# A change to a kernel

A Trainium2 kernel in raw Bass. Each change is traced through the code before it is run; then its result is given, and at the end why.

## The inputs

The reference program's inputs, by name, type and shape:

~~~text
x: float32 [2, 1024, 2048]
ctx_4096: float32 [2, 2048, 2048]
L0_xattn_x1_scale: float32 [1]
L0_xattn_x1_zp: float32 [1]
L0_xattn_x2_scale: float32 [1]
L0_xattn_x2_zp: float32 [1]
L0_ffn_weight_q3: int8 [131072, 12]
L0_ffn_weight_norm: float32 [131072, 1]
L0_ffn_bias: float32 [2048]
~~~

## The kernel

This version passes the check below. Parts that the changes do not touch are left out, as marked.

~~~python
import concourse.bass as bass
from concourse import mybir
from contextlib import ExitStack
P = 128
B, M, D = 2, 1024, 2048
N = 512
NC = D // N
T = D // P
RT = M // P
NT = B * RT
I = 4
G = NT // I
H1 = B * NC * RT // I
GROUP = 32
BYTES = D * 3 // 8
BP = BYTES // P
EPS = 1e-5
RSQRT_SEED = float(0x5F3759DF)
# ... lines 19 to 27 stand in the diff
    ALU = mybir.AluOpType
    ACT = mybir.ActivationFunctionType
    AX = mybir.AxisListType
    x_rows = x.rearrange("b m n -> (b m) n")
    out_rows = out.rearrange("b m n -> (b m) n")
    x1_rows = nc.dram_tensor("x1_scratch", [NT * P, D], fp32, kind="Internal").ap()
    stack = ExitStack()
    with stack:
        def sb(name, shape, dt):
            return stack.enter_context(nc.sbuf_tensor(name, shape, dt))
        def sem(name):
            return stack.enter_context(nc.semaphore(name))
        W = sb("W", [P, NC, 2, T, N], fp16)
        u2 = W[:, 1]
        def u1T_rows(b, r, half):
            rows_ = W[:, NC - 1 - b].rearrange("p a t n -> p (a t n)")
            if half is None:
# ... lines 45 to 54 stand in the diff
        x_q = quant[:, D:2 * D]
# ... lines 56 to 75 stand in the diff
        ident_f = sb("ident_f", [P, P], fp32)
# ... lines 77 to 83 stand in the diff
        bn_g = sb("bn_g", [P, I, NC * 6], fp32)
        mv_x = sb("mv_x", [P, 2, 2], fp32)
        mv_1 = sb("mv_1", [P, I, 2], fp32)
        small = sb("small", [P, 8, I], fp32)
        rowsum = sb("rowsum", [P, NT], fp32)
        rowadd = sb("rowadd", [P, NT], fp32)
        acc = [stack.enter_context(nc.psum_tensor(f"acc{i}", [P, N], fp32)) for i in range(I)]
        tpA = stack.enter_context(nc.psum_tensor("tpA", [P, 2 * N], fp16))
        tpB = stack.enter_context(nc.psum_tensor("tpB", [P, 2 * N], fp16))
# ... lines 93 to 106 stand in the diff
        ident_clear = sem("ident_clear")
        gmax_ready = sem("gmax_ready")
        drv_link = sem("drv_link")
        drv_ready = sem("drv_ready")
        amax_ready = sem("amax_ready")
        wscale_link = sem("wscale_link")
        ctx_rounded = sem("ctx_rounded")
        u2_ready = sem("u2_ready")
# ... lines 115 to 126 stand in the diff
        tile_done = sem("tile_done")
        stats_done = sem("stats_done")
        rowadd_link = sem("rowadd_link")
        ystat_link = sem("ystat_link")
        yh_ready = sem("yh_ready")
        y_ready = sem("y_ready")
        yl_ready = sem("yl_ready")
        yT_done = sem("yT_done")
        yT_ready = sem("yT_ready")
# ... lines 136 to 141 left out
        word_link = sem("word_link")
# ... lines 143 to 145 left out
        wl_ready = sem("wl_ready")
        block = stack.enter_context(nc.Block())
        def tiles_before(h, i):
            return I * h + i + 1
        @block.sync
# ... lines 151 to 167 stand in the diff
                    n, c = RT * (s // NC) + I * j + i, s % NC
                    src = x_rows[n * P:(n + 1) * P, c * N:(c + 1) * N]
                else:
                    g, c = (h - H1) // NC, (h - H1) % NC
                    src = x1_rows[(I * g + i) * P:(I * g + i + 1) * P, c * N:(c + 1) * N]
                if h > 0:
                    sp.wait_ge(stored[i], 16 * h)
                    if h <= H1:
                        sp.wait_ge(stats_done, tiles_before(h - 1, i))
                sp.dma_start(resid[:, i], src).then_inc(resid_loaded[i], 16)
            def load_ahead(h, i):
                if i == 0:
                    load_resid(h, 3)
                elif h + 1 < H1 + G * NC:
                    load_resid(h + 1, i - 1)
            def store_x1(h, i):
                s, j = h // 2, h % 2
# ... lines 185 to 197 stand in the diff
                else:
                    sp.wait_ge(code_link, 16 * c)
                sp.dma_start(bytes_in, wq_chunks[:, bass.ds(c * NC, NC), :]).then_inc(bytes_loaded, 16)
# ... lines 201 to 248 stand in the diff
                    sp.wait_ge(tile_done, h * I + (i + 1))
                    sp.dma_start(out_rows[bass.ds((g * I + i) * P, P), bass.ds(c * N, N)], resid[:, i]).then_inc(stored[i], 16)
# ... lines 251 to 254 left out
                    else:
                        n, cc, j, hh = g * I + (i - 1), c + 1, i - 1, h + 1
# ... lines 257 to 264 stand in the diff
            step2(0, NC - 1, True, False)
            with sp.Fori(1, G - 1) as g:
                with sp.Fori(0, NC - 1) as c:
# ... lines 268 to 275 left out
        def _(pool):
            pool.memset(ones_h[:, :], 1.0).then_inc(const_set, 1)
# ... lines 278 to 282 left out
                                   pattern=[[-1, P]], channel_multiplier=1).then_inc(const_set, 1)
            pool.wait_ge(amax_ready, 1)
# ... lines 285 to 310 stand in the diff
                    act.wait_ge(u1T_done, m * 2 + (a + 1))
# ... lines 312 to 320 stand in the diff
                act.wait_ge(wscale_link, 5)
                act.activation(scaled, psC[:, :], ACT.Copy, scale=wscale).then_inc(scaled_ready, 1)
                for w, (bank, half) in enumerate(((tpB, 0), (tpW, 1))):
                    act.activation(words[:, w].bitcast(fp32), bank[:, half * N:(half + 1) * N], ACT.Copy,
                                   scale=65536.0).then_inc(top_ready, 1)
            def weights_high(n, c, t, src):
                act.wait_ge(wf_ready, n + 1)
# ... lines 328 to 388 stand in the diff
                transposed_y(i, i, 0)
                transposed_y(i, i, 1)
            act.wait_ge(acc_ready, I * H1)
            def next_group(g):
                y_high(g + 1, 0)
                for i in range(I):
                    act.wait_ge(acc_ready, g * (I * NC) + (I * (H1 + NC - 1) + i + 1))
# ... lines 396 to 408 left out
        def _(dve):
            TS, TT, STT = nc.vector.tensor_scalar, nc.vector.tensor_tensor, nc.vector.scalar_tensor_tensor
            def rsqrt(n, signal, base):
                v, y, t = small[:, 0, 0:n], small[:, 1, 0:n], small[:, 2, 0:n]
                TS(y.bitcast(i32), v.bitcast(i32), -0.5, RSQRT_SEED, ALU.mult, ALU.add).then_inc(signal, 1)
                for k in range(NEWTON):
# ... lines 415 to 417 left out
                    STT(t, t, -0.5, v, ALU.mult, ALU.mult).then_inc(signal, 1)
                    dve.wait_ge(signal, base + (3 * k + 3))
                    STT(y, t, 1.5, y, ALU.add, ALU.mult).then_inc(signal, 1)
                dve.wait_ge(signal, base + (3 * NEWTON + 1))
            def x_stats(pair):
                base = pair * XL
# ... lines 424 to 432 stand in the diff
                for a in range(2):
                    last = nc.vector.bn_aggr(mv_x[:, a, :], bn_x[:, a].rearrange("p c k -> p (c k)"))
                last.then_inc(xstat_link, 1)
                dve.wait_ge(xstat_link, base + 2)
                TT(small[:, 0, 0:2], mv_x[:, :, 1], small[:, 4, 0:2], ALU.add).then_inc(xstat_link, 1)
                dve.wait_ge(xstat_link, base + 3)
                rsqrt(2, xstat_link, base + 3)
                TS(small[:, 5, 0:2], small[:, 1, 0:2], inv1, None, ALU.mult).then_inc(xstat_link, 1)
                dve.wait_ge(xstat_link, base + (5 + 3 * NEWTON))
                TT(small[:, 3, 0:2], mv_x[:, :, 0], small[:, 5, 0:2], ALU.mult).then_inc(xstat_link, 1)
                dve.wait_ge(xstat_link, base + (6 + 3 * NEWTON))
                TS(small[:, 6, 0:2], small[:, 3, 0:2], -1.0, par[:, 1:2], ALU.mult, ALU.add).then_inc(xstat_link, 1)
            def take_x(pair, slot):
                m = pair * 2 + slot
# ... lines 447 to 453 stand in the diff
                if s >= 2:
                    dve.wait_ge(acc_ready, RT * (s - 1))
# ... lines 456 to 463 stand in the diff
                   ALU.add).then_inc(col_link, 1)
# ... lines 465 to 479 stand in the diff
                nc.vector.bn_stats(bn_1[:, n, c, :], resid[:, i]).then_inc(stats_done, 1)
            def y_stats(g):
                base = g * YL
                if isinstance(g, int) and g == 0:
                    dve.wait_ge(stats_done, RT * NC)
                    dve.wait_ge(x_rounded, NT)
# ... lines 486 to 491 left out
                for i in range(I):
                    last = nc.vector.bn_aggr(mv_1[:, i, :], bn_g[:, i, :])
# ... lines 494 to 498 left out
                TT(small[:, 3, :], mv_1[:, :, 0], small[:, 1, :], ALU.mult).then_inc(ystat_link, 1)
                nc.vector.tensor_copy(small[:, 5, :], small[:, 1, :]).then_inc(ystat_link, 1)
                dve.wait_ge(ystat_link, base + (6 + 3 * NEWTON))
                TS(small[:, 6, :], small[:, 3, :], -1.0, None, ALU.mult).then_inc(ystat_link, 1)
                dve.wait_ge(ystat_link, base + YL)
# ... lines 504 to 514 stand in the diff
                    dve.wait_ge(normsT_done, c)
                nc.vector.tensor_copy(
                    norms_2[:, :, :].rearrange("p o (k two) -> p (o k) two", two=2),
                    norms_in[:, :, :].rearrange("p o k -> p (o k)").unsqueeze(2).to_broadcast(
                        [P, NC * D // GROUP, 2])).then_inc(norms2_ready, 1)
# ... lines 520 to 544 left out
            def weights_unit2(c, u):
# ... lines 546 to 549 left out
                for k in range(2):
                    last = TS(codes2[:, a, k], words[:, word], 3 * (t + k), 7, ALU.logical_shift_right, ALU.bitwise_and)
# ... lines 552 to 566 left out
            for c_, z_ in ((c1, par[:, 1:2]), (c2, par[:, 3:4])):
                link(TS(c_, z_, 0.0, 255.0, ALU.max, ALU.min))
                link(TS(c_, c_, ROUND, None, ALU.add))
                link(TS(c_, c_, ROUND, None, ALU.subtract))
            TT(d2, c2, par[:, 3:4], ALU.subtract)
# ... lines 572 to 640 stand in the diff
                else:
# ... lines 642 to 647 stand in the diff
                    TS(wexp.bitcast(i32), wexp.bitcast(i32), 0x7F800000, None, ALU.bitwise_and).then_inc(wscale_link, 1)
                    dve.wait_ge(wscale_link, 2)
                    nc.vector.reciprocal(wscale, wexp).then_inc(wscale_link, 1)
                    dve.wait_ge(wscale_link, 3)
# ... lines 652 to 658 stand in the diff
            def residual(h, i, n, c):
                dve.wait_ge(resid_loaded[i], h * 16 + 16)
# ... lines 661 to 667 stand in the diff
                h = g * NC + c + H1
# ... lines 669 to 708 left out
        def _(pe):
            def transpose_x(pair, slot):
                m = pair * 2 + slot
                pe.wait_ge(u1_ready, m + 1)
                for a in range(2):
                    if not (isinstance(m, int) and m == 0):
                        pe.wait_ge(u1T_ready, m * 2 + (a - 1))
                    for t in range(T // 2):
                        k = a * T // 2 + t
                        last = nc.tensor.transpose(tp[a][:, t * P:(t + 1) * P],
                                                   rows[:, slot, k * P:(k + 1) * P], ident_h[:, :])
                    last.then_inc(u1T_done, 1)
            def transpose_y(y):
# ... lines 722 to 732 stand in the diff
                pe.wait_ge(norms2_ready, c + 1)
                for o in range(NC):
                    last = nc.tensor.transpose(psC[:, o * P:(o + 1) * P], norms_2[:, o, :], ident_f[:, :])
                last.then_inc(normsT_done, 1)
                pe.wait_ge(bytesh_ready, c + 1)
                for k in range(BP):
                    bank, half = ((tpA, 0), (tpA, 1), (tpB, 0), (tpB, 1), (tpW, 0), (tpW, 1))[k]
                    for o in range(NC):
# ... lines 741 to 765 stand in the diff
                pe.wait_ge(tile_done, h * I + (i + 1 - I))
                for t in range(T):
                    yh, yl = yT[:, i, 0, t, :], yT[:, i, 1, t, :]
                    wh, wl = W[:, c, 0, t, :], W[:, c, 1, t, :]
                    nc.tensor.matmul(acc[i][:, :], yh, wh, start=(t == 0), stop=False)
                    nc.tensor.matmul(acc[i][:, :], yh, wl, start=False, stop=False)
# ... lines 772 to 804 stand in the diff
                    with pe.Fori(0, 2) as j:
                        step(j)
# ... lines 807 to 850 left out
~~~

## The check

Each version is built for the chip and then run in the instruction-level simulator with its race detector on. The run must end, and the outputs must be finite and agree with the reference within bounds. A version can fail by a data race, a semaphore race, a deadlock, NaN or inf, wrong values, a read of memory that it has not written, or a refusal by the build. The simulator fills memory that was never written with NaN and refuses most reads of bytes that still belong to an earlier tile.

## Change 1, to the kernel above

~~~diff
--- before.py
+++ after.py
@@ -19,9 +19,11 @@
 ROUND = 12582912.0
 NEWTON = 3
 XL = 7 + 3 * NEWTON
+COPIES = 32
 YL = 7 + 3 * NEWTON
 UNITS = T // 2
 WPREP = 3
+DVE_SUMS = WPREP + 1
 def build(nc, x, ctx, s1, z1, s2, z2, wq, wn, bias, out):
     fp32, fp16, i32, i16, u8 = (mybir.dt.float32, mybir.dt.float16, mybir.dt.int32,
                                 mybir.dt.int16, mybir.dt.uint8)
@@ -45,10 +47,10 @@
                 return rows_[:, bass.ds(r * D, D)]
             return rows_[:, bass.ds(r * D + half * (D // 2), D // 2)]
         yT = sb("yT", [P, I, 2, T, P], fp16)
-        loads = yT[:, :].rearrange("p i a t m -> p (i a t m)").bitcast(fp32).rearrange(
+        ctx_in = yT[:, :].rearrange("p i a t m -> p (i a t m)").bitcast(fp32).rearrange(
             "p (a n) -> p a n", a=4)
-        ctx_in = loads[:, 0:2]
-        x_in = loads[:, 2:4]
+        x_in = W[:, 0].rearrange("p a t n -> p (a t n)").bitcast(fp32).rearrange("p (a n) -> p a n", a=4)
+        y0_in = W[:, NC - 1].rearrange("p a t n -> p (a t n)").bitcast(fp32).rearrange("p (a n) -> p a n", a=I)
         full = sb("full", [P, D], fp32)
         quant = full[:, :].bitcast(i16)
         ctx_q = quant[:, 0:D]
@@ -56,20 +58,22 @@
         rows = sb("rows", [P, 2, D], fp16)
         resid = sb("resid", [P, I, N], fp32)
         misc = sb("misc", [P, D], fp32)
-        shift = misc[:, 0:N]
+        shift = misc[0:2 * COPIES, 0:N // 2].bitcast(fp16)
         colpart = misc[:, N:2 * N].bitcast(fp16).rearrange("p (j n) -> p j n", j=2)
         coltmp = misc[:, 2 * N:4 * N].bitcast(fp16).rearrange("p (j n) -> p j n", j=4)
-        words = sb("words", [P, 2, N], i32)
-        bytes_in = words[:, :].rearrange("p a n -> p (a n)").bitcast(u8)[:, 0:NC * BYTES].rearrange(
+        scratch = sb("scratch", [P, 5 * N], fp32)
+        words = scratch[:, 0:2 * N].bitcast(i32).rearrange("p (a n) -> p a n", a=2)
+        bytes_in = scratch[:, 0:2 * N].bitcast(u8)[:, 0:NC * BYTES].rearrange(
             "p (o k) -> p o k", o=NC)
-        norms_all = words[:, :].rearrange("p a n -> p (a n)").bitcast(fp32)
-        wtmp = sb("wtmp", [P, 3 * N], fp32)
+        norms_all = scratch[:, 0:2 * N]
+        wtmp = scratch[:, 2 * N:5 * N]
+        y_in = [full[:, :], scratch[:, 0:D]]
         wf = wtmp[:, 0:2 * N].rearrange("p (a n) -> p a n", a=2)
         codes = wf.bitcast(i32)
         wf2 = full[:, :].rearrange("p (b a n) -> p b a n", b=2, a=2)
         codes2 = rows[:, :].rearrange("p a n -> p (a n)").bitcast(i32).rearrange("p (b a n) -> p b a n", b=2, a=2)
         scaled = wtmp[:, 2 * N:3 * N]
-        bytes_h = wtmp[:, :].bitcast(fp16)[:, 0:NC * BYTES].rearrange("p (o k) -> p o k", o=NC)
+        bytes_h = wtmp.bitcast(fp16)[:, 0:NC * BYTES].rearrange("p (o k) -> p o k", o=NC)
         norms_in = norms_all[:, 3 * D // 8:D // 2].rearrange("p (o k) -> p o k", o=NC)
         norms_2 = sb("norms_2", [P, NC, P], fp32)
         ident_h = sb("ident_h", [P, P], fp16)
@@ -77,7 +81,7 @@
         ones_h = sb("ones_h", [P, P], fp16)
         par = sb("par", [P, 4], fp32)
         drv = sb("drv", [P, 16], fp32)
-        inv1, inv2, c1, c2, d1, d2, s12, s12d1, s12d2, kd1, amax, gmax, wexp, wscale = (
+        inv1, inv2, c1, c2, d1, d2, s12, d1c, s12d2, kd1, amax, gmax, wexp, wscale = (
             drv[:, n:n + 1] for n in range(14))
         bn_x = sb("bn_x", [P, 2, NC, 6], fp32)
         bn_1 = sb("bn_1", [P, NT, NC, 6], fp32)
@@ -93,14 +97,17 @@
         tp = [tpA, tpB]
         psC = stack.enter_context(nc.psum_tensor("psC", [P, N], fp32))
         tpW = stack.enter_context(nc.psum_tensor("tpW", [P, 2 * N], fp16))
+        tpy = [tpA[:, :], tpB[:, :], psC[:, :].bitcast(fp16), tpW[:, :]]
+        sums = tpW[:, 0:2 * NT].bitcast(fp32)
         par_loaded = sem("par_loaded")
         bias_loaded = sem("bias_loaded")
         normsall_loaded = sem("normsall_loaded")
-        ctx_loaded = [sem(f"ctx_loaded{j}") for j in range(2)]
-        x_loaded = [sem(f"x_loaded{j}") for j in range(2)]
+        ctx_loaded = [sem(f"ctx_loaded{j}") for j in range(4)]
+        x_loaded = [sem(f"x_loaded{j}") for j in range(4)]
         resid_loaded = [sem(f"resid_loaded{i}") for i in range(I)]
         stored = [sem(f"stored{i}") for i in range(I)]
-        x1_loaded = sem("x1_loaded")
+        y0_loaded = [sem(f"y0_loaded{i}") for i in range(I)]
+        x1_loaded = [sem(f"x1_loaded{j}") for j in range(2)]
         bytes_loaded = sem("bytes_loaded")
         norms_loaded = sem("norms_loaded")
         const_set = sem("const_set")
@@ -115,12 +122,14 @@
         col_link = sem("col_link")
         colpart_ready = sem("colpart_ready")
         colsum_done = sem("colsum_done")
+        shift_high = sem("shift_high")
         shift_ready = sem("shift_ready")
         xstat_link = sem("xstat_link")
         x_rounded = sem("x_rounded")
         u1_ready = sem("u1_ready")
         u1T_done = sem("u1T_done")
         u1T_ready = sem("u1T_ready")
+        rowsum_done = sem("rowsum_done")
         rowsum_ready = sem("rowsum_ready")
         acc_ready = sem("acc_ready")
         resid_ready = sem("resid_ready")
@@ -151,17 +160,6 @@
         def _(sp):
             for n, v in enumerate((s1, z1, s2, z2)):
                 sp.dma_start(par[:, n:n + 1], v.partition_broadcast(P)).then_inc(par_loaded, 16)
-            def load_ctx(v):
-                b, c, q = v // 16, v // 4 % NC, v % 4
-                if v >= 2:
-                    sp.wait_ge(ctx_rounded, v - 1)
-                src = ctx[b, q * 4 * P:(q + 1) * 4 * P, c * N:(c + 1) * N]
-                sp.dma_start(ctx_in[:, v % 2].rearrange("p (t n) -> p t n", t=4),
-                             src.rearrange("(t p) n -> p t n", p=P)).then_inc(ctx_loaded[v % 2], 16)
-            def load_x(m):
-                if m >= 2:
-                    sp.wait_ge(x_rounded, m - 1)
-                sp.dma_start(x_in[:, m % 2], x_rows[m * P:(m + 1) * P, :]).then_inc(x_loaded[m % 2], 16)
             def load_resid(h, i):
                 if h < H1:
                     s, j = h // 2, h % 2
@@ -185,13 +183,19 @@
                 n, c = RT * (s // NC) + I * j + i, s % NC
                 sp.wait_ge(tile_done, tiles_before(h, i))
                 sp.dma_start(x1_rows[n * P:(n + 1) * P, c * N:(c + 1) * N], resid[:, i]).then_inc(stored[i], 16)
-            def load_x1(y):
-                if isinstance(y, int) and y == 0:
-                    sp.wait_ge(u2_ready, 4 * B * NC)
-                    sp.wait_ge(rowsum_ready, NT)
-                else:
-                    sp.wait_ge(yl_ready, y)
-                sp.dma_start(full[:, :], x1_rows[bass.ds(y * P, P), :]).then_inc(x1_loaded, 16)
+            def load_y0(i):
+                if i == 0:
+                    sp.wait_ge(acc_ready, RT * NC)
+                    for n in range(I):
+                        sp.wait_ge(stored[n], 16 * RT)
+                sp.dma_start(y0_in[:, i], x1_rows[i * P:(i + 1) * P, :]).then_inc(y0_loaded[i], 16)
+            def load_x1(g, i):
+                y = g * I + i
+                if isinstance(g, int) and g == 1 and i < 2:
+                    sp.wait_ge(wl_ready, NC * UNITS)
+                else:
+                    sp.wait_ge(yl_ready, y - 1)
+                sp.dma_start(y_in[i % 2], x1_rows[bass.ds(y * P, P), :]).then_inc(x1_loaded[i % 2], 16)
             def load_weights(c):
                 if isinstance(c, int) and c == 0:
                     sp.wait_ge(amax_ready, 1)
@@ -201,48 +205,25 @@
                 sp.dma_start(norms_in[:, :, :], wn_chunks[:, bass.ds(c * NC, NC), :]).then_inc(norms_loaded, 16)
             wq_chunks = wq.rearrange("g b -> (g b)").rearrange("(o p k) -> p o k", p=P, k=BYTES // 4).bitcast(u8)
             wn_chunks = wn.rearrange("g b -> (g b)").rearrange("(o p k) -> p o k", p=P, k=D // GROUP)
-            load_x(0)
-            load_x(1)
-            for v in range(4):
-                load_ctx(v)
-            load_resid(0, 0)
-            load_x(2)
-            load_x(3)
-            load_resid(0, 1)
-            load_resid(0, 2)
-            load_ctx(4)
-            load_x(4)
-            load_x(5)
+            for i in range(3):
+                load_resid(0, i)
             sp.dma_start(norms_all.rearrange("p (o k) -> p o k", k=D // GROUP), wn_chunks).then_inc(normsall_loaded, 16)
             for h in range(H1):
                 if h == 3:
                     load_weights(0)
-                if h >= H1 - 2:
-                    for n in range(I):
-                        sp.wait_ge(stored[n], 16 * RT)
-                    load_x1(2 * (h - H1 + 2))
                 for i in range(I):
                     store_x1(h, i)
                     load_ahead(h, i)
-                    if i == 0 and h < H1 - 2:
-                        load_ctx(2 * h + 5)
-                    if i == 1 and h < 5:
-                        load_x(2 * h + 6)
-                    if i == 2 and h < H1 - 3:
-                        load_ctx(2 * h + 6)
-                    if i == 3 and h < 5:
-                        load_x(2 * h + 7)
-                    if i == 1 and h >= H1 - 2:
-                        load_x1(2 * (h - H1 + 2) + 1)
+                    if i == I - 1 and H1 - 2 - I <= h < H1 - 2:
+                        load_y0(h - (H1 - 2 - I))
             load_weights(1)
-            sp.wait_ge(shift_ready, B * NC)
-            sp.wait_ge(resid_ready, I * H1)
-            sp.wait_ge(colsum_done, B * NC)
+            sp.wait_ge(acc_ready, I * H1)
             sp.dma_start(misc[:, :], bias.partition_broadcast(P)).then_inc(bias_loaded, 16)
             def step2(g, c, last_c, last_g, weights=False):
                 h = g * NC + c + H1
                 if last_c and not last_g:
-                    load_x1(g * I + I)
+                    load_x1(g + 1, 0)
+                    load_x1(g + 1, 1)
                 for i in range(I):
                     if i == I - 1 and weights:
                         load_weights(c + 2)
@@ -257,8 +238,8 @@
                     if not (last_g and last_c and i > 0):
                         sp.wait_ge(stored[j], hh * 16)
                         sp.dma_start(resid[:, j], x1_rows[bass.ds(n * P, P), bass.ds(cc * N, N)]).then_inc(resid_loaded[j], 16)
-                    if last_c and not last_g and i < I - 1:
-                        load_x1(g * I + (I + i + 1))
+                    if last_c and not last_g and i < I - 2:
+                        load_x1(g + 1, i + 2)
             with sp.Fori(0, NC - 2) as c:
                 step2(0, c, False, False, True)
             step2(0, NC - 2, False, False)
@@ -285,26 +266,40 @@
             pool.partition_all_reduce(gmax, amax, P, bass.bass_isa.ReduceOp.max).then_inc(gmax_ready, 1)
         @block.scalar
         def _(act):
-            def round_ctx(vp, slot):
-                v = vp * 2 + slot
-                act.wait_ge(ctx_loaded[slot], vp * 16 + 16)
+            def load_ctx(v):
+                b, c, q = v // 16, v // 4 % NC, v % 4
+                load_ctx_at(v % 4 if v < 4 else v % 2, b * D + q * 4 * P, c * N)
+            def load_ctx_at(slot, row, col):
+                src = ctx_rows[bass.ds(row, 4 * P), bass.ds(col, N)]
+                act.dma_start(ctx_in[:, slot].rearrange("p (t n) -> p t n", t=4),
+                              src.rearrange("(t p) n -> p t n", p=P)).then_inc(ctx_loaded[slot], 16)
+            def x_slot(pair, a):
+                return 2 * (pair % 2) + a if isinstance(pair, int) and pair < 4 else a
+            def load_x(pair, a):
+                slot = x_slot(pair, a)
+                act.dma_start(x_in[:, slot], x_rows[bass.ds((pair * 2 + a) * P, P), :]).then_inc(x_loaded[slot], 16)
+            def round_ctx(vp, a):
+                v = vp * 2 + a
+                if isinstance(vp, int) and vp < 2:
+                    slot = v
+                    act.wait_ge(ctx_loaded[slot], 16)
+                else:
+                    slot = a
+                    act.wait_ge(ctx_loaded[slot], vp * 16)
                 if not (isinstance(v, int) and v == 0):
                     act.wait_ge(u2_ready, v)
                 act.activation(ctx_q, ctx_in[:, slot], ACT.Relu, bias=par[:, 3:4], scale=inv2).then_inc(ctx_rounded, 1)
-            def round_x(pair, slot):
-                m = pair * 2 + slot
-                act.wait_ge(x_loaded[slot], pair * 16 + 16)
+            def round_x(pair, a, load):
+                m, slot = pair * 2 + a, x_slot(pair, a)
+                act.wait_ge(x_loaded[slot], 16 * (pair // 2 + 1) if isinstance(pair, int) and pair < 4 else pair * 16 - 16)
                 act.wait_ge(xstat_link, pair * XL + XL)
                 if not (isinstance(m, int) and m == 0):
                     act.wait_ge(u1_ready, m)
-                    act.wait_ge(rowsum_ready, m)
-                act.activation(x_q, x_in[:, slot], ACT.Relu, bias=small[:, 6, slot:slot + 1],
-                               scale=small[:, 5, slot:slot + 1]).then_inc(x_rounded, 1)
-            def sum_x(pair, slot):
-                m = pair * 2 + slot
-                act.wait_ge(u1_ready, m + 1)
-                act.activation(x_q.bitcast(fp16), rows[:, slot], ACT.Copy,
-                               accum_out=rowsum[:, bass.ds(m, 1)]).then_inc(rowsum_ready, 1)
+                act.activation(x_q, x_in[:, slot], ACT.Relu, bias=small[:, 6, a:a + 1],
+                               scale=small[:, 5, a:a + 1]).then_inc(x_rounded, 1)
+                if load is not None:
+                    act.wait_ge(x_rounded, m + 1)
+                    load_x(load, a)
             def transposed_x(pair, slot, b):
                 m = pair * 2 + slot
                 for a in range(2):
@@ -312,9 +307,7 @@
                     act.activation(u1T_rows(b, m - RT * b, a), tp[a][:, :], ACT.Copy).then_inc(u1T_ready, 1)
             def shift_rows(s):
                 act.wait_ge(colsum_done, s + 1)
-                if s > 0:
-                    act.wait_ge(resid_ready, RT * s)
-                act.activation(shift, psC[:, :], ACT.Copy, scale=s12d1).then_inc(shift_ready, 1)
+                act.activation(shift, psC[0:2 * COPIES, :], ACT.Copy, scale=d1c[0:2 * COPIES]).then_inc(shift_high, 1)
             def weights_prep(c):
                 act.wait_ge(normsT_done, c + 1)
                 act.wait_ge(bytesT_done, c + 1)
@@ -328,61 +321,102 @@
                 act.activation(W[:, c, 0, bass.ds(t, 2), :], src, ACT.Copy).then_inc(wh_ready, 1)
             def y_high(g, i):
                 y = g * I + i
-                act.wait_ge(x1_loaded, y * 16 + 16)
+                if isinstance(g, int) and g == 0:
+                    src = y0_in[:, i]
+                    act.wait_ge(y0_loaded[i], 16)
+                else:
+                    src = y_in[i % 2]
+                    act.wait_ge(x1_loaded[i % 2], g * 32 + (16 * (i // 2) - 16))
                 act.wait_ge(ystat_link, g * YL + YL)
                 if not (isinstance(y, int) and y == 0):
                     act.wait_ge(yT_done, y * 4 - 2)
+                    act.wait_ge(yl_ready, y)
                 else:
                     act.wait_ge(u1T_done, 2 * NT)
-                act.activation(rows[:, 0], full[:, :], ACT.Identity, bias=small[:, 6, i:i + 1],
+                act.activation(rows[:, 0], src, ACT.Identity, bias=small[:, 6, i:i + 1],
                                scale=small[:, 5, i:i + 1]).then_inc(yh_ready, 1)
             def transposed_y(y, i, part):
                 for a in range(2):
                     act.wait_ge(yT_done, y * 4 + (2 * part + a + 1))
                     act.activation(yT[:, i, part, a * T // 2:(a + 1) * T // 2, :].rearrange("p t m -> p (t m)"),
-                                   tp[a][:, :], ACT.Copy).then_inc(yT_ready, 1)
+                                   tpy[2 * part + a], ACT.Copy).then_inc(yT_ready, 1)
+            ctx_rows = ctx.rearrange("b k n -> (b k) n")
+            for pair, v in ((0, 0), (1, 2)):
+                for a in range(2):
+                    load_x(pair, a)
+                for a in range(2):
+                    load_ctx(v + a)
+            def ctx_unit(v):
+                round_ctx(v // 2, v % 2)
+                nxt = v + 4 if v < 2 else v + 2
+                if v not in (2, 3):
+                    act.wait_ge(ctx_rounded, v + 1)
+                    load_ctx(nxt)
             act.wait_ge(drv_ready, 1)
-            def round_pair(pair):
-                round_x(pair, 0)
-                sum_x(pair, 0)
-                round_x(pair, 1)
-                sum_x(pair, 1)
-            round_pair(0)
-            round_ctx(0, 0)
+            ctx_unit(0)
+            round_x(0, 0, 2)
+            round_x(0, 1, 2)
+            ctx_unit(1)
             transposed_x(0, 0, 0)
             transposed_x(0, 1, 0)
-            round_ctx(0, 1)
-            round_ctx(1, 0)
-            round_ctx(1, 1)
+            ctx_unit(2)
+            round_x(1, 0, 3)
+            round_x(1, 1, 3)
+            ctx_unit(3)
             shift_rows(0)
-            round_pair(1)
             transposed_x(1, 0, 0)
             transposed_x(1, 1, 0)
-            for j in range(2):
-                round_ctx(j + 2, 0)
-                round_pair(j + 2)
-                transposed_x(j + 2, 0, 0)
-                transposed_x(j + 2, 1, 0)
-                round_ctx(j + 2, 1)
+            round_x(2, 0, 4)
+            round_x(2, 1, 4)
+            transposed_x(2, 0, 0)
+            transposed_x(2, 1, 0)
+            round_x(3, 0, None)
+            round_x(3, 1, None)
+            ctx_unit(4)
+            transposed_x(3, 0, 0)
+            transposed_x(3, 1, 0)
+            ctx_unit(5)
+            ctx_unit(6)
+            ctx_unit(7)
             for s in range(1, B * NC - 1):
                 if s == WPREP:
                     weights_prep(0)
                 shift_rows(s)
-                with act.Fori(0, 2) as j:
-                    round_ctx(j + (2 * s + 2), 0)
+                def step(j):
+                    h = j + 2 * s
+                    def ctx_step(a):
+                        round_ctx(h + 2, a)
+                        if isinstance(j, int):
+                            if h + 3 >= 2 * B * NC:
+                                return
+                            now = nxt = (h + 3) // 2
+                        else:
+                            now, nxt = s + 1, s + 2
+                        act.wait_ge(ctx_rounded, h * 2 + (a + 5))
+                        row = [b * D + q * 4 * P for b, q in ((now // NC, 2 + a), (nxt // NC, a))]
+                        col = [n % NC * N for n in (now, nxt)]
+                        load_ctx_at(a, j * (row[1] - row[0]) + row[0] if now != nxt else row[(h + 3) % 2 == 0],
+                                    j * (col[1] - col[0]) + col[0])
+                    ctx_step(0)
                     if s in (1, 2):
-                        round_x(j + (2 * s + 2), 0)
-                        sum_x(j + (2 * s + 2), 0)
-                    round_ctx(j + (2 * s + 2), 1)
+                        more = s == 1 or (isinstance(j, int) and j == 0)
+                        round_x(h + 2, 0, h + 3 if more else None)
+                    ctx_step(1)
                     if s in (1, 2):
-                        round_x(j + (2 * s + 2), 1)
-                        transposed_x(j + (2 * s + 2), 0, 1)
-                        sum_x(j + (2 * s + 2), 1)
-                        transposed_x(j + (2 * s + 2), 1, 1)
+                        round_x(h + 2, 1, h + 3 if more else None)
+                        transposed_x(h + 2, 0, 1)
+                        transposed_x(h + 2, 1, 1)
                     if s >= WPREP:
                         n = j + 2 * (s - WPREP)
                         weights_high(n, 0, n * 2, wf)
+                if s in (2, B * NC - 2):
+                    for j in range(2):
+                        step(j)
+                else:
+                    with act.Fori(0, 2) as j:
+                        step(j)
             shift_rows(B * NC - 1)
+            act.wait_ge(shift_ready, B * NC)
             act.wait_ge(ctx_rounded, 4 * B * NC)
             for i in range(I):
                 y_high(0, i)
@@ -424,9 +458,14 @@
                 if not (isinstance(pair, int) and pair == 0):
                     dve.wait_ge(x_rounded, pair * 2)
                 for a in range(2):
-                    dve.wait_ge(x_loaded[a], pair * 16 + 16)
+                    if isinstance(pair, int) and pair < 4:
+                        slot = 2 * (pair % 2) + a
+                        dve.wait_ge(x_loaded[slot], 16 * (pair // 2 + 1))
+                    else:
+                        slot = a
+                        dve.wait_ge(x_loaded[slot], pair * 16 - 16)
                     for c in range(NC):
-                        last = nc.vector.bn_stats(bn_x[:, a, c, :], x_in[:, a, c * N:(c + 1) * N])
+                        last = nc.vector.bn_stats(bn_x[:, a, c, :], x_in[:, slot, c * N:(c + 1) * N])
                 last.then_inc(xstat_link, 1)
                 dve.wait_ge(xstat_link, base + 1)
                 nc.vector.memset(small[:, 4, :], EPS)
@@ -447,7 +486,6 @@
                 dve.wait_ge(x_rounded, m + 1)
                 if not (isinstance(m, int) and m < 2):
                     dve.wait_ge(u1T_done, m * 2 - 2)
-                    dve.wait_ge(rowsum_ready, m - 1)
                 TS(rows[:, slot], x_q, 255.0, c1, ALU.min, ALU.subtract).then_inc(u1_ready, 1)
             def take_ctx(vp, slot, s, q):
                 dve.wait_ge(ctx_rounded, vp * 2 + (slot + 1))
@@ -456,8 +494,8 @@
                 TS(u2[:, s % 2, bass.ds(q * 4, 4), :], ctx_q.rearrange("p (t n) -> p t n", t=4),
                    255.0, c2, ALU.min, ALU.subtract).then_inc(u2_ready, 1)
             def sum_ctx(s, j):
-                n = j + 2 * s
-                dve.wait_ge(u2_ready, n * 2 + 2)
+                n = j + 2 * (s - DVE_SUMS)
+                dve.wait_ge(u2_ready, s * 4 + (j * 2 + 2))
                 if not (isinstance(n, int) and n == 0):
                     dve.wait_ge(colpart_ready, n)
                 TT(coltmp, u2[:, s % 2, bass.ds(j * 8, 4), :], u2[:, s % 2, bass.ds(j * 8 + 4, 4), :],
@@ -465,15 +503,18 @@
                 dve.wait_ge(col_link, n * 2 + 1)
                 TT(coltmp[:, 0:2], coltmp[:, 0:2], coltmp[:, 2:4], ALU.add).then_inc(col_link, 1)
                 dve.wait_ge(col_link, n * 2 + 2)
-                if s > 0:
+                if s > DVE_SUMS:
                     dve.wait_ge(colsum_done, s)
                 TT(colpart[:, j, :], coltmp[:, 0], coltmp[:, 1], ALU.add).then_inc(colpart_ready, 1)
-            def add_shift(h, i, s):
+            def shift_low(s):
+                low = slice(COPIES, 2 * COPIES)
+                dve.wait_ge(shift_high, s + 1)
+                STT(shift[low], psC[low, :], d1c[low], shift[low], ALU.mult, ALU.subtract).then_inc(shift_ready, 1)
+            def row_sums(b):
+                dve.wait_ge(rowsum_done, RT * (b + 1))
+                nc.vector.tensor_copy(rowsum[:, RT * b:RT * (b + 1)], sums[:, RT * b:RT * (b + 1)]).then_inc(rowsum_ready, 1)
+            def finish_x1(h, i, n, c):
                 dve.wait_ge(resid_loaded[i], h * 16 + 16)
-                dve.wait_ge(shift_ready, s + 1)
-                TT(resid[:, i], resid[:, i], shift, ALU.add).then_inc(resid_ready, 1)
-            def finish_x1(h, i, n, c):
-                dve.wait_ge(resid_ready, h * I + (i + 1))
                 dve.wait_ge(acc_ready, h * I + (i + 1))
                 STT(resid[:, i], acc[i][:, :], s12, resid[:, i], ALU.mult, ALU.add).then_inc(tile_done, 1)
                 dve.wait_ge(tile_done, h * I + (i + 1))
@@ -504,11 +545,12 @@
             def take_y(g, i):
                 y = g * I + i
                 dve.wait_ge(yh_ready, y + 1)
-                TS(full[:, :], full[:, :], small[:, 5, i:i + 1], small[:, 6, i:i + 1], ALU.mult, ALU.add).then_inc(y_ready, 1)
+                src = y0_in[:, i] if isinstance(g, int) and g == 0 else y_in[i % 2]
+                TS(src, src, small[:, 5, i:i + 1], small[:, 6, i:i + 1], ALU.mult, ALU.add).then_inc(y_ready, 1)
                 dve.wait_ge(y_ready, y + 1)
                 if not (isinstance(y, int) and y == 0):
                     dve.wait_ge(yT_done, y * 4)
-                TT(rows[:, 1], full[:, :], rows[:, 0], ALU.subtract).then_inc(yl_ready, 1)
+                TT(rows[:, 1], src, rows[:, 0], ALU.subtract).then_inc(yl_ready, 1)
             def weights_in(c):
                 dve.wait_ge(norms_loaded, c * 16 + 16)
                 if not (isinstance(c, int) and c == 0):
@@ -572,69 +614,77 @@
             link(TT(d1, c1, par[:, 1:2], ALU.subtract))
             TS(kd1, d1, float(D), None, ALU.mult)
             TT(s12d2, s12, d2, ALU.mult)
-            TT(s12d1, s12, d1, ALU.mult).then_inc(drv_ready, 1)
+            TS(d1c, d1, 1.0 / COPIES, None, ALU.mult).then_inc(drv_ready, 1)
             dve.wait_ge(drv_ready, 1)
             x_stats(0)
+            take_ctx(0, 0, 0, 0)
             take_x(0, 0)
             take_x(0, 1)
-            take_ctx(0, 0, 0, 0)
             take_ctx(0, 1, 0, 1)
-            sum_ctx(0, 0)
+            x_stats(1)
             take_ctx(1, 0, 0, 2)
-            take_ctx(1, 1, 0, 3)
-            sum_ctx(0, 1)
-            x_stats(1)
             take_x(1, 0)
             take_x(1, 1)
-            dve.wait_ge(normsall_loaded, 16)
-            nc.vector.tensor_reduce(out=amax, in_=norms_all, axis=AX.X, op=ALU.max,
-                                    apply_absolute_value=True).then_inc(amax_ready, 1)
+            take_ctx(1, 1, 0, 3)
             for s in range(B * NC):
                 b, c = s // NC, s % NC
+                shift_low(s)
                 if s == WPREP:
                     weights_words(0)
                 if s == B * NC - 1:
                     y_stats(0)
+                if s == NC + 1:
+                    row_sums(1)
                 def step(j):
                     h = j + 2 * s
                     def tile(i):
                         finish_x1(h, i, j * I + (RT * b + i), c)
                     n = j + 2 * (s - WPREP)
-                    if s == B * NC - 1:
-                        take_y(0, 2 * j)
-                    if s == 0:
-                        add_shift(h, 0, s)
+                    if s == 0 and j == 0:
+                        x_stats(2)
+                        tile(0)
+                        take_x(2, 0)
+                        take_x(2, 1)
+                        tile(1)
+                        x_stats(3)
+                        tile(2)
+                        take_x(3, 0)
+                        tile(3)
+                        take_x(3, 1)
+                        take_ctx(2, 0, 1, 0)
+                    elif s == 0:
+                        tile(0)
+                        take_ctx(2, 1, 1, 1)
+                        tile(1)
+                        take_ctx(3, 0, 1, 2)
+                        tile(2)
+                        take_ctx(3, 1, 1, 3)
+                        tile(3)
+                    elif s in (1, 2):
+                        x_stats(h + 2)
                         tile(0)
                         take_ctx(h + 2, 0, s + 1, j * 2)
-                        x_stats(h + 2)
                         take_x(h + 2, 0)
+                        tile(1)
+                        take_ctx(h + 2, 1, s + 1, j * 2 + 1)
                         take_x(h + 2, 1)
-                    else:
-                        if s < 3:
-                            x_stats(h + 2)
-                        if s < B * NC - 1:
-                            take_ctx(h + 2, 0, s + 1, j * 2)
-                        add_shift(h, 0, s)
-                        if s < 3:
-                            take_x(h + 2, 0)
+                        tile(2)
+                        tile(3)
+                    elif s < B * NC - 1:
                         tile(0)
-                    add_shift(h, 1, s)
-                    tile(1)
-                    if s == B * NC - 1:
-                        take_y(0, 2 * j + 1)
-                    else:
+                        take_ctx(h + 2, 0, s + 1, j * 2)
+                        tile(1)
                         take_ctx(h + 2, 1, s + 1, j * 2 + 1)
                         sum_ctx(s + 1, j)
-                    add_shift(h, 2, s)
-                    if s in (1, 2):
-                        take_x(h + 2, 1)
-                    tile(2)
-                    add_shift(h, 3, s)
-                    if WPREP <= s < B * NC - 1:
+                        tile(2)
                         weights_unit(n, 0, (s - WPREP) // 2)
-                    tile(3)
-                    if WPREP <= s < B * NC - 1:
+                        tile(3)
                         weights_low(n, 0, n * 2, wf)
+                    else:
+                        for i in range(I):
+                            if i % 2 == 0:
+                                take_y(0, 2 * j + i // 2)
+                            tile(i)
                 if s in (0, B * NC - 1):
                     for j in range(2):
                         step(j)
@@ -642,6 +692,11 @@
                     with dve.Fori(0, 2) as j:
                         step(j)
                 if s == 0:
+                    row_sums(0)
+                    dve.wait_ge(normsall_loaded, 16)
+                    nc.vector.tensor_reduce(out=amax, in_=norms_all, axis=AX.X, op=ALU.max,
+                                            apply_absolute_value=True).then_inc(amax_ready, 1)
+                if s == 1:
                     dve.wait_ge(gmax_ready, 1)
                     TS(wexp, gmax, 2.0 ** -100, 2.0 ** 100, ALU.max, ALU.min).then_inc(wscale_link, 1)
                     dve.wait_ge(wscale_link, 1)
@@ -652,7 +707,7 @@
                     TS(wscale, wscale, 2.0 / 7.0, None, ALU.mult).then_inc(wscale_link, 2)
                 if s == WPREP - 1:
                     weights_in(0)
-            dve.wait_ge(rowsum_ready, NT)
+            dve.wait_ge(rowsum_ready, B)
             TS(rowadd[:, :], rowsum[:, :], kd1, s12d2, ALU.add, ALU.mult).then_inc(rowadd_link, 1)
             dve.wait_ge(rowadd_link, 1)
             dve.wait_ge(bias_loaded, 16)
@@ -661,7 +716,7 @@
                 STT(resid[:, i], resid[:, i], rowadd[:, bass.ds(n, 1)], misc[:, bass.ds(c * N, N)],
                     ALU.add, ALU.add).then_inc(resid_ready, 1)
             def finish_out(h, i):
-                dve.wait_ge(resid_ready, h * I + (i + 1))
+                dve.wait_ge(resid_ready, (h - H1) * I + (i + 1))
                 dve.wait_ge(acc_ready, h * I + (i + 1))
                 STT(resid[:, i], acc[i][:, :], wexp, resid[:, i], ALU.mult, ALU.add).then_inc(tile_done, 1)
             def step2(g, c):
@@ -722,11 +777,11 @@
                 for part, ready in enumerate((yh_ready, yl_ready)):
                     pe.wait_ge(ready, y + 1)
                     for a in range(2):
-                        if not (isinstance(y, int) and y == 0 and part == 0):
-                            pe.wait_ge(yT_ready, y * 4 + (2 * part + a - 1))
+                        if not (isinstance(y, int) and y == 0):
+                            pe.wait_ge(yT_ready, y * 4 + (2 * part + a - 3))
                         for t in range(T // 2):
                             k = a * T // 2 + t
-                            last = nc.tensor.transpose(tp[a][:, t * P:(t + 1) * P],
+                            last = nc.tensor.transpose(tpy[2 * part + a][:, t * P:(t + 1) * P],
                                                        rows[:, part, k:D:T], ident_h[:, :])
                         last.then_inc(yT_done, 1)
             def transpose_weights(c):
@@ -741,25 +796,42 @@
                         last = nc.tensor.transpose(bank[:, half * N + o * P:half * N + (o + 1) * P],
                                                    bytes_h[:, o, k:BYTES:BP], ident_h[:, :])
                 last.then_inc(bytesT_done, 1)
-            def sum_columns(s):
-                pe.wait_ge(colpart_ready, 2 * (s + 1))
+            def sum_slices(s, q0, q1):
                 if s > 0:
                     pe.wait_ge(shift_ready, s)
                 if s == WPREP:
                     pe.wait_ge(scaled_ready, 1)
+                for t in range(4 * q0, 4 * q1):
+                    last = nc.tensor.matmul(psC[:, :], ones_h[:, :], u2[:, s % 2, t, :], start=(t == 0), stop=(t == T - 1))
+                if q1 == 4:
+                    last.then_inc(colsum_done, 1)
+            def sum_columns(s):
+                pe.wait_ge(colpart_ready, 2 * (s - DVE_SUMS + 1))
+                pe.wait_ge(shift_ready, s)
                 for j in range(2):
                     last = nc.tensor.matmul(psC[:, :], ones_h[:, :], colpart[:, j, :], start=(j == 0), stop=(j == 1))
                 last.then_inc(colsum_done, 1)
+            def slices1(i, s, r, ts):
+                for t in ts:
+                    nc.tensor.matmul(acc[i][:, :], u1T_rows(s // NC, r, None)[:, t * P:(t + 1) * P],
+                                     u2[:, s % 2, t, :], start=(t == 0), stop=False)
+            def finish1(i, s, r):
+                pe.wait_ge(shift_ready, s + 1)
+                nc.tensor.matmul(acc[i][:, :], ones_h[0:2 * COPIES, :], shift, start=False, stop=True).then_inc(acc_ready, 1)
+                if s % NC == 0:
+                    b = s // NC
+                    for t in range(T):
+                        last = nc.tensor.matmul(sums[:, bass.ds(RT * b + r, 1)], u1T_rows(b, r, None)[:, t * P:(t + 1) * P],
+                                                ones_h[:, 0:1], start=(t == 0), stop=(t == T - 1))
+                    last.then_inc(rowsum_done, 1)
             def product1(h, i, s, j):
                 b = s // NC
                 if s % NC == 0:
                     pe.wait_ge(u1T_ready, (j * I + (RT * b + i + 1)) * 2)
                 if not (isinstance(h, int) and h == 0):
                     pe.wait_ge(tile_done, h * I + (i + 1 - I))
-                for t in range(T):
-                    last = nc.tensor.matmul(acc[i][:, :], u1T_rows(b, j * I + i, None)[:, t * P:(t + 1) * P],
-                                            u2[:, s % 2, t, :], start=(t == 0), stop=(t == T - 1))
-                last.then_inc(acc_ready, 1)
+                slices1(i, s, j * I + i, range(T))
+                finish1(i, s, j * I + i)
             def product2(h, i, y, c, first):
                 if first:
                     pe.wait_ge(yT_ready, y * 4 + 4)
@@ -772,33 +844,51 @@
                     last = nc.tensor.matmul(acc[i][:, :], yl, wh, start=False, stop=(t == T - 1))
                 last.then_inc(acc_ready, 1)
             pe.wait_ge(const_set, 3)
-            for slot in range(2):
-                transpose_x(0, slot)
-            for s in range(B * NC):
+            for a in range(2):
+                transpose_x(0, a)
+            for q in range(4):
+                pe.wait_ge(u2_ready, q + 1)
+                sum_slices(0, q, q + 1)
+                for i in range(2):
+                    if q == 0:
+                        pe.wait_ge(u1T_ready, 2 * i + 2)
+                    slices1(i, 0, i, range(4 * q, 4 * q + 4))
+            for a in range(2):
+                transpose_x(1, a)
+            for i in range(2):
+                finish1(i, 0, i)
+            for i in range(2):
+                product1(0, 2 + i, 0, 0)
+                transpose_x(2, i)
+            for i in range(I):
+                product1(1, i, 0, 1)
+                if i < 2:
+                    transpose_x(3, i)
+            for s in range(1, B * NC):
                 if s == WPREP:
                     pe.wait_ge(shift_ready, s)
                     pe.wait_ge(u1T_ready, 2 * NT)
+                    pe.wait_ge(rowsum_ready, 1)
                     transpose_weights(0)
                 pe.wait_ge(u2_ready, 4 * (s + 1))
-                sum_columns(s)
+                if s < DVE_SUMS:
+                    sum_slices(s, 0, 4)
+                else:
+                    sum_columns(s)
+                if s == NC:
+                    pe.wait_ge(word_link, 4)
                 def step(j):
                     h = j + 2 * s
                     for i in range(I):
                         product1(h, i, s, j)
-                        if s == 0 and j == 0 and i < 2:
-                            transpose_x(1, i)
-                        if s == 0 and j == 0 and i == 3:
-                            transpose_x(2, 0)
-                            transpose_x(2, 1)
-                        if s == 0 and j == 1 and i < 2:
-                            transpose_x(3, i)
                         if s in (1, 2) and i in (1, 3):
                             transpose_x(h + 2, i // 2)
-                        if i in (1, 3) and s == B * NC - 1:
-                            if i == 1:
-                                pe.wait_ge(word_link, 4)
+                        if s == B * NC - 1 and i in (1, 3):
+                            if i == 1 and j == 0:
+                                pe.wait_ge(rowsum_ready, B)
+                                pe.wait_ge(shift_ready, B * NC)
                             transpose_y(j * 2 + i // 2)
-                if s in (0, B * NC - 1):
+                if s == B * NC - 1:
                     for j in range(2):
                         step(j)
                 else:
~~~

### Trace

1. The diff, in order.
 - Constants: COPIES=32, DVE_SUMS=4.
 - `x_in` moves to W[:,0] (4 slots). `y0_in` is W[:,3]. `ctx_in` becomes 4 slots of yT. `shift` becomes fp16 [64,512] in misc. `words` and `wtmp` merge into `scratch` (10 KiB, same total). `y_in` is full or scratch[:,0:D].
 - `s12d1` becomes `d1c`. `tpy` names four banks. `sums` is a view of tpW.
 - Semaphores: ctx_loaded and x_loaded ×4, y0_loaded ×4, x1_loaded ×2, shift_high, rowsum_done.
 - SP loses the ctx and x loads and gains load_y0 and a new load_x1. ACT issues the ctx and x loads, and sum_x goes. DVE loses add_shift and gains shift_low and row_sums. finish_out counts resid_ready from zero.
 - PE: sum_slices, finish1 (shift added by a matmul), row sums by matmul, four-bank transpose_y, new opening.

2. Views. W[:,0] holds 2·16·512 fp16 = 8192 fp32 = 4×2048. yT holds 4·2·16·128 fp16, again 4×2048 fp32. `shift` covers misc columns 0–255; colpart starts at 512. u1T uses W[:,3] for b=0 and W[:,2] for b=1; u2 is W[:,1]. Thus x_in overlaps only weight chunk 0, first written at s=3. weights_high there waits `wf_ready`, which DVE raises after its last take_x, and that waited for x_rounded 16. Closed.

3. x slots. `x_slot` gives pairs 0,2,4,5,6,7 slots 0/1 and pairs 1,3 slots 2/3. Waits: pair 0 → 16, pair 2 → 16·(1+1)=32, pair 4 → 64−16=48, pair 7 → 96, the sixth load. Pairs 1 and 3 want 16 and 32. DVE uses the same numbers. A reload follows `act.wait_ge(x_rounded, m + 1)`, and round_x had waited for `xstat_link`, so both readers are finished. One load per semaphore is in flight.

4. ctx slots. v=0..3 take slots 0..3; then slot 0 receives 4, 6, 8. At v=4, vp·16=32 is the second load of slot 0; at v=8, 64 is the fourth. Addresses: s=1, j=0 loads v+2 with h+3=5, unit 2, q=2+a, which is row[0]. j=1 gives h+3=6, unit 3, q=a, row[1], by `j * (row[1] - row[0]) + row[0]`. The batch crossing (s=2) is unrolled, choosing row[0] for odd h+3. At s=6, j=1, h+3=16 returns. v stops at 31, and ctx_rounded reaches 32 before yT is reused.

5. Does the opening deadlock? ACT runs ctx0, x0, x1, ctx1, transposed 0–1, ctx2, x2, x3, ctx3, shift_rows(0). DVE: take_ctx 0, x 0–1, ctx1, x_stats(1), ctx2, x 2–3, ctx3. take_x(1,1) wants u1T_done 4, which PE raises before its slices. PE's q=3 wants u2_ready 4, then colsum_done reaches 1. transpose_x(1,1) wants u1T_ready 5, which ACT gives after shift_rows(0). finish1 wants shift_ready 1 from shift_low(0).
 Later, round_x(2,1) wants u1_ready 5, from take_x(2,0) after tile(0), whose acc_ready 1 comes from finish1(0). take_x(3,0) wants u1T_done 10, after product1(0,2). take_ctx 5 needs ACT past transposed_x(3,1), hence PE past product1(1,1), which wants tile_done 2, already given. No cycle.

6. Shift arithmetic. ACT writes `d1c·psC` to rows 0–63; `STT(shift[low], psC[low, :], d1c[low], shift[low], ALU.mult, ALU.subtract)` makes rows 32–63 the remainder. Ones times 64 rows gives 32·(high+low)=d1·colsum, and finish_x1 multiplies by s12, as s12·d1 did. With d1 a rounding difference of at most 0.5 for zero points inside 0–255, 2048·255·0.5/32 is about 8160, inside fp16. All three inputs start at partition 32, so the Trainium skill's warning about two Vector SBUF inputs in different quadrants is not met; one input is PSUM, which is allowed.

7. Can shift or psC be overwritten early? shift_rows(s+1) waits colsum_done s+2, from matmuls behind every finish1 of s; the Trainium skill's TensorE page says matmuls complete in program order. The next psC write waits `shift_ready`, after DVE's read, itself after shift_high. At s=3 scaled_ready covers the norms. Ordered.

8. Row sums. lhsT u1T times ones_h[:,0:1] over 16 t gives each row's sum in one fp32 column. Per the Trainium skill's PSUM page, first_mm clears a bank's bits but not its data; the groups are sequential, so earlier columns survive. b=0 is copied at rowsum_done 8; transpose_weights(0) waits rowsum_ready 1. For b=1, PE waits word_link 4 at s=4; row_sums(1) runs at s=5, and transpose_y waits rowsum_ready 2. The word_link increments are in left-out lines; the old wait for it guarded tpA/tpB, and the count of 4 fits two words of two links, so tpW is probably covered too.

9. Column sums. sum_ctx is called for s+1=4..7 only; n starts at 0 and colpart_ready 2(s−3) is 2, 4, 6, 8. Units 0..3 use sum_slices. For s=5 the colpart write waits colsum_done 5, which covers unit 4.

10. y path. load_y0(0) at h=10 waits acc_ready 32, the last read of b=0's u1T, and stored 128, eight stores per slot. take_y in place stays on y0_in until s=7; chunk 3's weights_high waits `wf_ready`, which DVE raises later, and weights_low waits `wh_ready`. transpose_y uses yT_ready y·4+…−3: y=1 wants 1, 2, 3, 4, the four earlier copies. psC is freed by shift_ready 8. At s=7 take_y(0,1) wants yT_done 4, from PE after product1(14,1), which needs h=13's tiles and shift_ready 8, from shift_low(7) earlier on DVE. Live.

11. Later groups. load_x1(1,0/1) wait wl_ready 32, all weights, freeing full and scratch. SP has already served step2(0,2) entirely by then, so the weights can finish. y=6 waits yl_ready 5, the use of y=4 in the same slot. x1_loaded targets: g=1 gives 16,16,32,32; g=2 starts at 48. y_high's new `yl_ready, y` protects rows[:,0].

12. Remaining counts. resid_ready now rises only in residual(), so `(h - H1) * I + (i + 1)` starts at 1. The bias load waits acc_ready 64, after every shift and colpart read. amax follows normsall_loaded, before load_weights at h=3 can overwrite it. d1c is complete at drv_ready.

13. Open point: transpose_weights(1) writes psC and tpW, which transposed_y(3) now also reads. Its caller is left out; tpA/tpB already needed yT_ready there, but whether that wait stands before the psC write is unseen.

14. Forecast: every printed hazard closes. The riskiest new access is the b=1 row sums and y transposes in tpW/psC, closed by `pe.wait_ge(word_link, 4)`, `rowsum_ready, B` and `shift_ready, B * NC`. A PSUM race in the unseen caller is the main doubt. A pass is expected.

Verdict before the run: it passes the check (chance of passing: 77 in 100).

### Result

The version passed the check.

## Why change 1 passed

A near version failed with a data race:

~~~text
RaceCondition: Single-core race (core 0)
WRITE(rows) without proper synchronization with prior op READ(rows) which is DVE instruction #664, but this WRITE is only synchronized with DVE instructions through #662.
Prior Instruction I-3786 : DVE TensorTensor wait:S[yT_done]>=16 out=[dt.float16@rows_set+2048:[[4096, 128], [1, 2048]]] in=[dt.float32@full_set:[[2048, 128], [1, 2048]], dt.float16@rows_set:[[4096, 128], [1, 2048]]] op=AluOpType.subtract  update:S[yl_ready]++1
[cut]
~~~

From that version to this one:

~~~diff
--- before.py
+++ after.py
@@ -331,4 +331,5 @@
                 if not (isinstance(y, int) and y == 0):
                     act.wait_ge(yT_done, y * 4 - 2)
+                    act.wait_ge(yl_ready, y)
                 else:
                     act.wait_ge(u1T_done, 2 * NT)
~~~

The easiest place to break is `rows[:, 0]`, which `y_high` writes on ACT and `take_y` reads on DVE in `TT(rows[:, 1], src, rows[:, 0], ALU.subtract).then_inc(yl_ready, 1)`.

Before the change this was ordered indirectly: `load_x1` waited `yl_ready, y`, and `y_high` waited for that load through `x1_loaded`. With two `y_in` slots, `load_x1` waits only `yl_ready, y - 1`, or `wl_ready` for the first two tiles of group 1. The load therefore no longer proves that the last subtract is done. `yT_done, y * 4 - 2` covers only PE's high-part transposes of the previous tile.

The added `act.wait_ge(yl_ready, y)` restores the order. The near version differs by this line alone. The prior instruction in its message is a DVE subtract that reads `rows` and `full`, waits `yT_done` for 16 and raises `yl_ready`. Since `take_y` waits `y * 4`, this is y=4, the first tile of group 1. The writer is cut from the message; it is likely `y_high` for y=5, whose load waited only for the weights.

The rule, that a write must be ordered after the prior read, comes from the message; the missing order comes from the code.

On a chip. No chip run of this version is shown, and a pass in the simulator leaves that open.

The trace in hindsight. The forecast was right. Step 11 decided it with "y_high's new `yl_ready, y` protects rows[:,0]", but in one sentence, without showing that the new load waits had dropped the old order. Step 14 named tpW/psC as riskiest instead; the near version broke at `rows`.



Step 13's doubt about `transpose_weights(1)` on psC and tpW is settled for the simulator by the pass. Step 8 guessed at word_link's left-out increments ("probably covered too"); the run reports no race there. Step 2's account of who raises wf_ready also rests on left-out lines.

To carry over. When a single load buffer becomes two slots and the load's wait is relaxed by one tile, check every other buffer that the old wait ordered through the load. Each such buffer, like `rows[:, 0]` here, needs a wait that covers its last reader: its own, if no remaining wait does.
